# Filler matmuls that keep the TensorE clock warm across the kernel's waits, with a zero operand and two new semaphores

A Trainium2 kernel in raw Bass, reviewed for correctness before it was run.

## The reference

~~~python
import numpy as np
import jax
import jax.numpy as jnp
def _softmax(x, axis=-1):
    return jax.nn.softmax(x, axis=axis)
def _gelu(x):
    return jax.nn.gelu(x, approximate=True)
def _silu(x):
    return jax.nn.silu(x)
def _sigmoid(x):
    return jax.nn.sigmoid(x)
def _layernorm(x, axis=-1, eps=1e-05):
    m = jnp.mean(x, axis=axis, keepdims=True)
    v = jnp.var(x, axis=axis, keepdims=True)
    return (x - m) / jnp.sqrt(v + eps)
def _scatter_add(tgt, idx, src, axis=0):
    return tgt.at[idx].add(src)
def _segment_sum(src, seg, n):
    return jax.ops.segment_sum(src, seg, n)
kernel_name = 'mk_gnn_ffn_d1_gnn_r32_bd2e38'
def setup_inputs(seed: int=0):
    np.random.seed(seed)
    _w = jnp.asarray
    def _rec_inputs():
        import jax
        import jax.numpy as jnp
        _gk = jax.random.key(seed)
        x = -0.0002117 + 1 * jax.random.normal(jax.random.fold_in(_gk, 1), (3125, 256), jnp.float32)
        _s = jax.random.randint(jax.random.fold_in(_gk, 2), (25000,), 0, 3125, jnp.int32)
        _d = jax.random.randint(jax.random.fold_in(_gk, 3), (25000,), 0, 3125, jnp.int32)
        _loop = jnp.arange(3125, dtype=jnp.int32)
        src = jnp.concatenate([_s, _d, _loop])
        dst = jnp.concatenate([_d, _s, _loop])
        _o = jnp.argsort(dst, stable=True)
        src = src[_o]
        dst = dst[_o]
        return (x, src, dst)
    x, src, dst = _rec_inputs()
    def _L0_gnn_setup():
        import jax, jax.numpy as jnp
        import numpy as np
        N_NODES = 3125
        N_EDGES = 100000
        D = 256
        key = jax.random.key(seed)
        ks = jax.random.split(key, 6)
        x = jax.random.normal(ks[0], (N_NODES, D), dtype=jnp.float32)
        edge_src = jax.random.randint(ks[1], (N_EDGES,), 0, N_NODES, dtype=jnp.int32)
        edge_dst = jax.random.randint(ks[2], (N_EDGES,), 0, N_NODES, dtype=jnp.int32)
        w = jnp.ones((1,), dtype=jnp.float32) * 3.0
        W1 = jax.random.normal(ks[3], (64, D), dtype=jnp.float32) * 0.05
        W2 = jax.random.normal(ks[4], (32, 64), dtype=jnp.float32) * 0.1
        W3 = jax.random.normal(ks[5], (D, 32), dtype=jnp.float32) * 0.1
        return {'x': x, 'edge_src': edge_src, 'edge_dst': edge_dst, 'w': w, 'W1': W1, 'W2': W2, 'W3': W3}
    _L0_gnn_all = _L0_gnn_setup()
    _L0_gnn_in = {k: v for k, v in _L0_gnn_all.items() if k in ('w', 'W1', 'W2', 'W3')}
    del _L0_gnn_all
    def _L0_ffn_setup():
        import jax, jax.numpy as jnp
        import numpy as np
        E = 8
        K = 2
        D = 256
        H = 512
        DOUT = 256
        EPS = 1e-05
        key = jax.random.key(seed)
        ks = jax.random.split(key, 9)
        s = 0.02
        return {'x': jax.random.normal(ks[0], (4, 256, D), jnp.float32), 'gamma': 1.0 + 0.05 * jax.random.normal(ks[1], (D,), jnp.float32), 'beta': 0.05 * jax.random.normal(ks[2], (D,), jnp.float32), 'Wr': 0.01 * jax.random.normal(ks[3], (D, E), jnp.float32), 'br': jnp.zeros((E,), jnp.float32), 'W1': s * jax.random.normal(ks[4], (E, D, H), jnp.float32), 'b1': s * jax.random.normal(ks[5], (E, H), jnp.float32), 'W2': s * jax.random.normal(ks[6], (E, H, DOUT), jnp.float32), 'b2': s * jax.random.normal(ks[7], (E, DOUT), jnp.float32)}
    _L0_ffn_all = _L0_ffn_setup()
    _L0_ffn_in = {k: v for k, v in _L0_ffn_all.items() if k in ('gamma', 'beta', 'Wr', 'br', 'W1', 'b1', 'W2', 'b2')}
    del _L0_ffn_all
    return {'x': x, 'src': src, 'dst': dst, 'L0_gnn_w': _L0_gnn_in['w'], 'L0_gnn_W1': _L0_gnn_in['W1'], 'L0_gnn_W2': _L0_gnn_in['W2'], 'L0_gnn_W3': _L0_gnn_in['W3'], 'L0_ffn_gamma': _L0_ffn_in['gamma'], 'L0_ffn_beta': _L0_ffn_in['beta'], 'L0_ffn_Wr': _L0_ffn_in['Wr'], 'L0_ffn_br': _L0_ffn_in['br'], 'L0_ffn_W1': _L0_ffn_in['W1'], 'L0_ffn_b1': _L0_ffn_in['b1'], 'L0_ffn_W2': _L0_ffn_in['W2'], 'L0_ffn_b2': _L0_ffn_in['b2']}
def reference(x, src, dst, L0_gnn_w, L0_gnn_W1, L0_gnn_W2, L0_gnn_W3, L0_ffn_gamma, L0_ffn_beta, L0_ffn_Wr, L0_ffn_br, L0_ffn_W1, L0_ffn_b1, L0_ffn_W2, L0_ffn_b2):
    import jax
    import jax.numpy as jnp
    def _L0_gnn_ref(x, edge_src, edge_dst, w, W1, W2, W3):
        import jax, jax.numpy as jnp
        import numpy as np
        N_NODES = 3125
        N_EDGES = 100000
        D = 256
        agg = jax.ops.segment_sum(x[edge_dst], edge_src, num_segments=N_NODES)
        y = agg + w * x
        h = jax.nn.relu(jnp.einsum('nd,hd->nh', y, W1))
        h = jax.nn.relu(jnp.einsum('nh,gh->ng', h, W2))
        h = jax.nn.relu(jnp.einsum('ng,og->no', h, W3))
        return h + x
    def _L0_ffn_ref(x, gamma, beta, Wr, br, W1, b1, W2, b2):
        import jax, jax.numpy as jnp
        import numpy as np
        E = 8
        K = 2
        D = 256
        H = 512
        DOUT = 256
        EPS = 1e-05
        mu = jnp.mean(x, axis=-1, keepdims=True)
        var = jnp.mean(jnp.square(x - mu), axis=-1, keepdims=True)
        xn = (x - mu) * jax.lax.rsqrt(var + EPS) * gamma + beta
        logits = jnp.einsum('bsd,de->bse', xn, Wr) + br
        top_vals, top_idx = jax.lax.top_k(logits, K)
        w = jax.nn.softmax(top_vals, axis=-1)
        w_full = jnp.einsum('bsk,bske->bse', w, jax.nn.one_hot(top_idx, E, dtype=w.dtype))
        y = jnp.zeros(x.shape[:-1] + (DOUT,), x.dtype)
        for e in range(E):
            h = jax.nn.gelu(jnp.einsum('bsd,dh->bsh', xn, W1[e]) + b1[e], approximate=False)
            y_e = jnp.einsum('bsh,hd->bsd', h, W2[e]) + b2[e]
            y = y + y_e * w_full[..., e, None]
        return y
    x = x + _L0_gnn_ref(_layernorm(x, axis=-1), src, dst, L0_gnn_w, L0_gnn_W1, L0_gnn_W2, L0_gnn_W3)
    x = x + _L0_ffn_ref(_layernorm(x, axis=-1)[None], L0_ffn_gamma, L0_ffn_beta, L0_ffn_Wr, L0_ffn_br, L0_ffn_W1, L0_ffn_b1, L0_ffn_W2, L0_ffn_b2)[0]
    return x
_drawn_inputs = setup_inputs
def setup_inputs(seed=0):
    import zlib
    import numpy as np
    out = dict(_drawn_inputs(seed))
    spreads = {'L0_ffn_br': (0.0, 0.312)}
    factors = {'L0_ffn_gamma': 8.0,
     'L0_ffn_beta': 8.0,
     'L0_ffn_Wr': 3.117,
     'L0_ffn_b1': 22.076,
     'L0_ffn_b2': 8.0}
    for name, (base, spread) in spreads.items():
        noise = np.random.default_rng([zlib.crc32(name.encode()), seed]).standard_normal(out[name].shape)
        drawn = base * np.exp(spread * noise) if base else spread * noise
        out[name] = jnp.asarray(drawn.astype(out[name].dtype))
    for name, factor in factors.items():
        out[name] = (out[name] * factor).astype(out[name].dtype)
    return out
~~~

## The kernel before

This version passed the check below.

Parts that the change does not touch are left out, as marked.

~~~python
from contextlib import ExitStack
import concourse.bass as bass
from concourse import mybir
from concourse.alu_op_type import AluOpType as ALU
F32 = mybir.dt.float32
BF16 = mybir.dt.bfloat16
F16 = mybir.dt.float16
I32 = mybir.dt.int32
ACT = mybir.ActivationFunctionType
AX = mybir.AxisListType
P = 128
N = 3125
E = 53125
D = 256
T = 125
NT = N // T
G = 5
NG = NT // G
F1, F2 = 64, 32
EC = E // T
WD = 5
NQ = T // WD
NW = NT * NQ
CH = P
WC = WD * NT
WC2 = WC + 1
WB = 8
NBUF = 3
NC = -(-NQ // WB)
MAX_ROUNDS = -(-E // CH)
NX = 8
DW = D + 2
H = 512
KD, KH = D // P, H // P
NB = (2 * N + NX * (P - 1)) // P
MIN_QUADS = -(-(-(-2 * N // P)) // 4)
MAX_QUADS = NB // 4
EPS = 1e-5
MAGIC = 12582912.0
HALF_RANGE = 2048
NO_EDGE = -2.0e5
BIG = 3.0e38
def build(nc, x, src, dst, gnn_w, gW1, gW2, gW3, gamma, beta, Wr, br, W1, b1, W2, b2, out):
    ctx = ExitStack()
    with ctx:
        def sb(name, shape, dt, where=ctx, align=32):
            return where.enter_context(nc.sbuf_tensor(name, shape, dt, align_bytes=align))
        def sem(name):
            return ctx.enter_context(nc.semaphore(name))
        def ds(start, size):
            return bass.DynSlice(start, size)
        kl_dram = nc.dram_tensor("edge_key_lo", [E + CH, 2], F32, kind="Internal").ap()
        tok_dram = nc.dram_tensor("token_rows", [N + 1, DW], F32, kind="Internal").ap()
        res = sb("res", [T, NT, D], F32, align=512)
        z = sb("z", [T, NT, F1], F32)
        ident = sb("ident", [P, P], F32)
        iota = sb("iota", [P, P], F32)
        count_up = sb("count_up", [P, P], BF16)
        part = sb("part", [P, 1], F32)
        later = sb("later", [P, P], BF16)
        ones16 = sb("ones16", [P, P], BF16)
        ones = sb("ones", [P, P], F32)
        eps = sb("eps", [P, 1], F32)
        eps2 = sb("eps2", [P, 1], F32)
        zeros16 = sb("zeros16", [1, 512], BF16)
        b1_rows = sb("b1_rows", [NX * KH, P], F32)
        b1T = sb("b1T", [P, NX, KH], F32)
        gW1T = sb("gW1T", [P, KD, F1], F32)
        gW2T = sb("gW2T", [F1, F2], F32)
        gW3T = sb("gW3T", [P, D], F32)
        h2T = sb("h2T", [P, G, T], F32)
        wr_sb = sb("wr_sb", [P, KD, NX], F32)
        wr_gam = sb("wr_gam", [P, KD, NX], F32)
        br_sb = sb("br_sb", [T, NX], F32)
        br_bet = sb("br_bet", [T, NX], F32)
        gamT = sb("gamT", [P, KD], F32)
        betT = sb("betT", [P, KD], F32)
        w_sb = sb("w_sb", [P, 1], F32)
        tile1 = sb("tile1", [T, NT], F32)
        ex_m8 = sb("ex_m8", [T, NT, NX], F32)
        logit = sb("logit", [T, NT, NX], F32)
        zero_row = sb("zero_row", [1, DW], F32)
        tok_id = sb("tok_id", [T, 2, 2], F32)
        quads_before = sb("quads_before", [1, NB], F32)
        top = sb("top", [T, 12, NT], F32)
        key_thr = sb("key_thr", [P, NW], F32)
        dst_thr = sb("dst_thr", [T, NG], F32)
        hi_bias = sb("hi_bias", [P, 3], F32)
        rounds_f = sb("rounds_f", [1, 4], F32)
        rounds_i = sb("rounds_i", [1, 1], I32)
        psum = ctx.enter_context(nc.psum_tensor("psum", [P, 8, 512], F32))
        acc = psum[:, 0:4, :].rearrange("p b c -> p (b c)")
        L = {n: sem("load_" + n) for n in ("dst", "src", "nextrow", "small", "few", "experts")}
        x_in = [sem(f"load_x{g}") for g in range(NG)]
        c_pool, c_dve, c_pe = sem("const_pool"), sem("const_dve"), sem("const_pe")
        c_act, c_more = sem("const_act"), sem("const_more")
        link_dve, link_round, link_late = sem("link_dve"), sem("link_round"), sem("link_late")
        hi_got, kl_ready, kl_stored = sem("hi_got"), sem("kl_ready"), sem("kl_stored")
        crossing, rows_psum, rows_used = sem("crossing"), sem("rows_psum"), sem("rows_used")
        unsorted_dve, unsorted_pe = sem("unsorted_dve"), sem("unsorted_pe")
        start_dve, start_pe, size_dve, size_pe = sem("start_dve"), sem("start_pe"), sem("size_dve"), sem("size_pe")
        idx_ready, got_key = sem("idx_ready"), sem("got_key")
        rounds_ready = sem("rounds_ready")
        gW1_centred, var_ready, std_ready, rstd_ready = sem("gW1_centred"), sem("var_ready"), sem("std_ready"), sem("rstd_ready")
        xT_psum, xT_sb, z_psum, z_sb = sem("xT_psum"), sem("xT_sb"), sem("z_psum"), sem("z_sb")
        res_sum, zhi, zrest, zmid, zsplit = sem("res_sum"), sem("zhi"), sem("zrest"), sem("zmid"), sem("zsplit")
        keyT_psum, keyT_sb = sem("keyT_psum"), sem("keyT_sb")
        onehots, win_psum, win_sb = sem("onehots"), sem("win_psum"), sem("win_sb")
        at_in, applied, cts_pad = [[sem(f"at_in{i}_{k}") for k in range(2)] for i in range(NBUF)], sem("applied"), sem("cts_pad")
        y_ready, yT_psum, yT_sb = sem("y_ready"), sem("yT_psum"), sem("yT_sb")
        h2_psum, h2_sb, h3_psum = sem("h2_psum"), sem("h2_sb"), sem("h3_psum")
        tok_var, tok_std, tok_scale, tok_norm = sem("tok_var"), sem("tok_std"), sem("tok_scale"), sem("tok_norm")
        h3_used = sem("h3_used")
        res_stored, wgt_exp, wgt_ready = sem("res_stored"), sem("wgt_exp"), sem("wgt_ready")
        tok_stored, tokT_psum, tokT_sb = sem("tok_stored"), sem("tokT_psum"), sem("tokT_sb")
# ... lines 116 to 203 left out
        pblk16 = sb("pblk16", [T, 2, NT, 2], BF16, route)
        plane16 = sb("plane16", [T, 2, NT, 2], BF16, route)
        tile16 = sb("tile16", [T, NT, 2], BF16, route)
        pairno16 = sb("pairno16", [T, 2, NT, 2], BF16, route)
        oh_lane = sb("oh_lane", [T, 2, NT, P], BF16, route)
        oh_blk = sb("oh_blk", [T, 2, NT, NB], BF16, route)
        oh_val = sb("oh_val", [T, 2, 2, NT, NB], BF16, route)
# ... lines 211 to 244 left out
        PAIRS = ((0, 2), (2, 4), (4, 5))
        Z_BANK = (7, 0, 1, 2, 4)
        FILLED = [len(range(i, NT, NBUF)) for i in range(NBUF)]
        SHARES = ((0, 6), (6, 12), (12, 18), (18, NT))
        H3 = (6, 7, 0)
        TURN = (1, 2)
        ALL_BUT_LAST = NT - G
        halves = ((0, 3), (3, 5))
        SET = 5
        def at_count(r, i, par, half=1):
            return at_in[par][half], (r * FILLED[par] + i + 1) * 16
        PARTS = ((0, 12), (12, NT))
# ... lines 257 to 269 left out
        def all_blocks(eng, middle, body):
            for b in range(8):
                body(b, b % 4, b // 4, False)
            with eng.Fori(2, middle + 2) as i:
                for j in range(4):
                    body(4 * i + j, j, i, False)
            for j in range(4):
                body(4 * (middle + 2) + j, j, middle + 2, True)
# ... lines 278 to 280 left out
        def _(sp):
            edges_of = {n: v.rearrange("(p c) -> p c", c=EC) for n, v in (("dst", dst), ("src", src))}
            spread(sp, edge_i[:, 0, :], edges_of["dst"], L["dst"])
            spread(sp, edge_i[:, 1, :], edges_of["src"], L["src"])
            sp.dma_start(gW1_sb[:], gW1).then_inc(L["small"], 16)
            sp.dma_start(gW2_sb[:], gW2).then_inc(L["small"], 16)
            sp.dma_start(gW3_sb[:], gW3.rearrange("(a p) f -> p a f", p=P)).then_inc(L["small"], 16)
            sp.dma_start(b1_rows[:], b1.rearrange("e (c p) -> (e c) p", p=P)).then_inc(L["small"], 16)
            sp.dma_start(next_i[0:T - 1, :], edges_of["dst"][1:T, 0:1], allow_slow_non_contiguous=True).then_inc(L["nextrow"], 16)
            load_x(sp, 1)
            load_x(sp, 3)
# ... lines 292 to 302 left out
            with sp.Fori(0, n_rounds) as r:
                def turn(kt, i, par, first=False):
                    sp.wait_ge(win_sb, r * NT * NC + (kt + 1) * NC)
                    sp.nop(nofuse=True)
# ... lines 307 to 322 left out
            for g in range(NG):
                sp.wait_ge(h3_used, (g + 1) * len(H3))
                spread(sp, out_t[:, g * G:(g + 1) * G, :], res[:, g * G:(g + 1) * G, :], res_stored)
            sp.dma_start(tok_dram[N:N + 1, :], zero_row[:]).then_inc(tok_stored, 16)
            for g in range(NG):
                sp.wait_ge(tok_norm, (g + 1) * G)
                sp.wait_ge(wgt_ready, 1 if g < NG - 1 else 2)
                spread(sp, tok_t[:, g * G:(g + 1) * G, :], tok[:, g * G:(g + 1) * G, :], tok_stored)
            def let_scatter(b, j, i, last):
                if not (static(b) and b < 1):
                    rows_of = sp.value_load(landed[0:1, ds(b, 1)], min_val=16, max_val=16 * (MAX_QUADS + 1))
                    sp.wait_ge(scattered[(j - 1) % 4], rows_of)
                    sp.nop(nofuse=True)
                if not (static(b) and b < 2):
                    sp.wait_ge(scattered[(j - 2) % 4], 16 * (i + 1 if j >= 2 else i))
                sp.nop(nofuse=True).then_inc(may_scatter, 1)
            sp.wait_ge(sidx_ready, 1)
            sp.wait_ge(res_stored, 32 * NG)
            all_blocks(sp, middle_quads(sp), let_scatter)
        @block.gpsimd
        def _(pool):
            pool.iota(iota[:], pattern=[[1, P]], base=0, channel_multiplier=0,
                      allow_small_or_imprecise_dtypes=True).then_inc(c_pool, 1)
            pool.iota(part[:], pattern=[[0, 1]], base=0, channel_multiplier=1,
                      allow_small_or_imprecise_dtypes=True).then_inc(c_pool, 1)
            pool.iota(key_thr[:], pattern=[[NT * WD, NW]], base=-NT * HALF_RANGE, channel_multiplier=0,
                      allow_small_or_imprecise_dtypes=True).then_inc(c_pool, 1)
            pool.iota(dst_thr[:], pattern=[[T * WD, NG]], base=-HALF_RANGE, channel_multiplier=WD,
                      allow_small_or_imprecise_dtypes=True).then_inc(c_pool, 1)
            pool.memset(hi_bias[:, 0:1], 0.5 / T - 0.5).then_inc(c_pool, 1)
            pool.memset(hi_bias[:, 1:2], MAGIC).then_inc(c_pool, 1)
            pool.memset(hi_bias[:, 2:3], -MAGIC).then_inc(c_pool, 1)
            pool.memset(ones[:], 1.0).then_inc(c_pool, 1)
            pool.memset(eps[:], EPS).then_inc(c_pool, 1)
            pool.memset(eps2[:], EPS * EPS).then_inc(c_pool, 1)
            pool.memset(pad[:], NO_EDGE).then_inc(c_pool, 1)
            pool.memset(start_f[:, NG:NG + 1], float(E)).then_inc(c_pool, 1)
            pool.memset(gW3T[:], 0.0).then_inc(c_more, 1)
            pool.memset(h2T[:].rearrange("p t n -> p (t n)"), 0.0).then_inc(c_more, 1)
# ... lines 362 to 403 left out
            def block(b, j, i, last):
                pool.wait_ge(index_ready, b + 1)
                pool.nop(nofuse=True)
                if not last:
                    gather_block(b + 4, j, move[:, j, 0:1])
                if not (static(b) and b < 2):
                    scatter_block(b - 2, (j - 2) % 4)
            pool.wait_ge(slots_ready, 1)
# ... lines 412 to 422 left out
        def _(act):
# ... lines 424 to 437 left out
            def copy_xT(g):
                if g >= 2:
                    act.wait_ge(z_psum, g - 1)
                for i, (t0, t1) in enumerate(PAIRS):
                    n, k = (t1 - t0) * KD * T, g * len(PAIRS) + i
                    act.wait_ge(xT_psum, k + 1)
                    act.copy(xT[:, g % 2, i, 0:n], psum[:, 5 + k % 2, 0:n]).then_inc(xT_sb, 1)
# ... lines 445 to 470 left out
            with act.Fori(0, n_rounds) as r:
# ... lines 472 to 475 left out
                def window(kt, par, c):
                    nw = min(WB, NQ - c * WB)
                    nb, wb = (2, WB // 2) if nw == WB else (1, nw)
                    bank = bank_of(c)
                    act.wait_ge(win_psum, 1 + r * NT * NC + kt * NC + c + 1)
                    d0 = c * WB * WD
                    act.copy(cts[:, par, :, d0:d0 + nw * WD].rearrange("p h (b d) -> p b h d", b=nb),
                             psum[:, bank:bank + nb, 0:wb * WC].rearrange("p b (d h) -> p b h d", h=NT)).then_inc(win_sb, 1)
                def tile(kt, i, par):
                    for half in range(2):
# ... lines 486 to 514 left out
            def copy_tokT(g):
                for t in range(G):
                    act.wait_ge(tokT_psum, g * G + t + 1)
                    act.copy(tokT[:, :, t, :], psum[:, TURN[(g * G + t) % len(TURN)], 0:KD * T].rearrange(
                        "p (k n) -> p k n", k=KD)).then_inc(tokT_sb, 1)
            act.wait_ge(L["few"], 80)
# ... lines 521 to 542 left out
            def copy_w1(b, j):
                e = act.value_load(ebi[0:1, ds(b, 1)], min_val=0, max_val=NX - 1)
                if not (static(b) and b < 2):
                    act.wait_ge(up_psum, b - 1)
                act.copy(w1_now[:, j % 2, :, :].rearrange("p k h -> p (k h)"),
                         w1_sb[:, ds(e, 1), :, :].rearrange("p a k h -> p (a k h)")).then_inc(w1_copied, 1)
            copy_w1(0, 0)
            def block(b, j, i, last):
                if not (last and j == 3):
                    copy_w1(b + 1, j + 1)
                act.wait_ge(up_sb, b + 1)
                if not (static(b) and b < 2):
                    act.wait_ge(down_psum, b - 1)
                act.activation(hT[:, j % 2, :, :].rearrange("p k n -> p (k n)"),
                               up[:, j % 2, :, :].rearrange("p k n -> p (k n)"), ACT.Gelu).then_inc(gelu_sb, 1)
            all_blocks(act, middle_quads(act), block)
        @block.tensor
        def _(pe):
            pe.wait_ge(c_dve, 1)
            pe.wait_ge(gW1_centred, 1)
            pe.wait_ge(L["small"], 64)
            for k in range(KD):
                pe.transpose(psum[:, 7, k * F1:(k + 1) * F1], gW1_sb[:, k * P:(k + 1) * P], ident[0:F1, 0:F1])
            pe.transpose(psum[0:F1, 7, 2 * F1:2 * F1 + F2], gW2_sb[:], ident[0:F2, 0:F2])
            for k in range(KD):
                last = pe.transpose(psum[0:F2, 7, 160 + k * P:160 + (k + 1) * P], gW3_sb[:, k, :], ident[:])
            last = pe.transpose(psum[:, 7, 416:416 + NX * KH], b1_rows[:], ident[0:NX * KH, 0:NX * KH])
            last.then_inc(c_pe, 1)
            def turn_x_rows(g):
                pe.wait_ge(x_in[g], 32)
                for i, (t0, t1) in enumerate(PAIRS):
                    n = g * len(PAIRS) + i
                    if n >= 2:
                        pe.wait_ge(xT_sb, n - 1)
                    for t in range(t0, t1):
                        for k in range(KD):
# ... lines 579 to 581 left out
            def first_layer(g):
                for i, (t0, t1) in enumerate(PAIRS):
                    pe.wait_ge(xT_sb, g * len(PAIRS) + i + 1)
                    for t in range(t0, t1):
                        for k in range(KD):
# ... lines 587 to 600 left out
            turn_x_rows(1)
            pe.wait_ge(rows_used, 1)
            pe.wait_ge(unsorted_dve, 1)
            pe.matmul(psum[:, 3, 0:1], ones[0:T, :], inv[:, 2:3], start=True, stop=True).then_inc(unsorted_pe, 1)
            first_layer(1)
            turn_x_rows(2)
            pe.wait_ge(start_dve, 1)
            pe.matmul(psum[0:NG, 3, P:P + T], start_f[:, 0:NG], ident[0:T, 0:T], start=True, stop=True)
            pe.matmul(psum[0:NG, 3, P + T:P + T + 1], start_f[0:1, 1:NG + 1], ident[0:1, 0:1],
                      start=True, stop=True).then_inc(start_pe, 1)
            first_layer(2)
            turn_x_rows(3)
            pe.wait_ge(size_dve, 1)
            pe.matmul(psum[0:1, 3, 0:NG], largest_size[:], ident[0:NG, 0:NG], start=True, stop=True).then_inc(size_pe, 1)
            first_layer(3)
            turn_x_rows(4)
            first_layer(4)
            pe.wait_ge(zhi, NG)
            pe.wait_ge(rounds_ready, 1)
            pe.wait_ge(c_more, 12)
            for b in range(4):
                pe.matmul(psum[:, b, :], ones16[0:1, :], zeros16[:], start=True, stop=True).then_inc(applied, 1)
            for s_ in (applied, win_psum):
                pe.matmul(psum[:, 5, :], ones16[0:1, :], zeros16[:], start=True, stop=True).then_inc(s_, 1)
            pe.wait_ge(zsplit, NG)
            n_rounds = pe.value_load(rounds_i[0:1, 0:1], min_val=1, max_val=MAX_ROUNDS)
            with pe.Fori(0, n_rounds) as r:
                pe.wait_ge(got_key, (r + 1) * 16 * NG)
                for a in range(2):
                    for g in range(NG):
                        last = pe.transpose(psum[:, 4 + 2 * a + g // 4, (g % 4) * T:(g % 4 + 1) * T], gath[:, g, :, a],
                                            ident[0:T, 0:T])
                        if g >= 3:
                            last.then_inc(keyT_psum, 1)
                pe.wait_ge(keyT_sb, (r + 1) * 4)
                def window(kt, par, c, early):
                    if c == 0:
                        pe.wait_ge(onehots, (r * NT + kt + 1) * 4)
                    if not early:
                        pe.wait_ge(win_sb, r * NT * NC + kt * NC + c - 1)
                    for q in range(c * WB, min((c + 1) * WB, NQ)):
                        i = q - c * WB
                        last = pe.matmul(psum[:, bank_of(c) + i // 4, (i % 4) * WC:(i % 4 + 1) * WC],
                                         oh_lo[:, par, q, :], oh_col[:, par, q, 0:WC], start=True, stop=True)
                    last.then_inc(win_psum, 1)
                def apply(kt, i, par, c):
                    if c % 2 == 0:
                        pe.wait_ge(*at_count(r, i, par, c // 2))
                    for h in range(*SHARES[c]):
                        for k in range(3):
                            last = pe.matmul(acc[:, h * F1:(h + 1) * F1], at[0:T, par, h, :],
                                             z3[:, ds(kt, 1), k, :].rearrange("p a f -> p (a f)"),
                                             start=False, stop=True, skip_group_check=True)
                    if c == NC - 1:
                        last.then_inc(applied, 1)
                for kt in range(NBUF):
                    for c in range(NC):
                        window(kt, kt, c, kt == 0 and c < 2)
                        if kt >= 2:
                            apply(kt - 2, 0, kt - 2, c)
                def tile(kt, i, par):
                    for c in range(NC):
                        window(kt, par, c, False)
                        apply(kt - 2, i if par == 2 else i - 1, (par + 1) % NBUF, c)
                later_tiles(pe, tile)
                for kt in (NT - 2, NT - 1):
                    for c in range(NC):
                        apply(kt, kt // NBUF, kt % NBUF, c)
            pe.wait_ge(L["few"], 80)
            def turn_y(g):
                pe.wait_ge(y_ready, g + 1)
                if g >= 1:
                    pe.wait_ge(h2_sb, 2 * g)
                for h, (t0, t1) in enumerate(halves):
                    for t in range(t0, t1):
                        last = pe.transpose(psum[0:F1, 4 + h, (t - t0) * T:(t - t0 + 1) * T], y1[:, g * G + t, :], ident[0:T, 0:T])
                    last.then_inc(yT_psum, 1)
            def second_layer(g):
                for h, (t0, t1) in enumerate(halves):
                    pe.wait_ge(yT_sb, g * 2 + h + 1)
                    pe.matmul(psum[0:F2, 4 + h, 0:(t1 - t0) * T], gW2T[:], y1T[:, t0:t1, :].rearrange("p t n -> p (t n)"),
                              start=True, stop=True).then_inc(h2_psum, 1)
            def third_layer(g):
                for i in range(len(H3)):
                    if g >= 1:
                        pe.wait_ge(h3_used, (g - 1) * len(H3) + i + 1)
                    for t in range(2 * i, min(2 * i + 2, G)):
                        pe.wait_ge(h2_sb, g * 2 + (1 if t < 3 else 2))
                        c = (t % 2) * D
                        last = pe.matmul(psum[0:T, H3[i], c:c + D], h2T[:, t, :], gW3T[:], start=True, stop=True)
                    last.then_inc(h3_psum, 1)
            def turn_tokens(g):
                for t in range(G):
                    i = g * G + t
                    pe.wait_ge(tok_norm, i + 1)
                    if i >= len(TURN):
                        pe.wait_ge(tokT_sb, i + 1 - len(TURN))
                    for k in range(KD):
                        last = pe.transpose(psum[:, TURN[i % len(TURN)], k * T:(k + 1) * T], tok[:, i, k * P:(k + 1) * P], ident[0:T, 0:T])
                    last.then_inc(tokT_psum, 1)
            def logits(g):
                if g == 0:
                    pe.wait_ge(bias_sb, 1)
                if g == NG - 1:
                    pe.wait_ge(logit_sb, 1)
                for t in range(G):
                    pe.wait_ge(tokT_sb, g * G + t + 1)
                    c = P + (g * G + t) * NX
                    for k in range(KD):
                        last = pe.matmul(psum[0:T, 3, c:c + NX], tokT[:, k, t, :], wr_gam[:, k, :], start=(k == 0), stop=(k == KD - 1))
                last.then_inc(logit_psum, 1)
            turn_y(0)
            second_layer(0)
            for k in range(NG + 2):
                if k + 1 < NG:
                    turn_y(k + 1)
                if 0 <= k - 2:
                    logits(k - 2)
                if k == 0:
                    pe.wait_ge(y_ready, NG)
                    pe.wait_ge(wr_ready, 1)
                    for i in range(KD):
                        last = pe.matmul(psum[0:T, 3, P - NX:P], betT[:, i:i + 1].broadcast_to([P, T]), wr_sb[:, i, :],
                                         start=(i == 0), stop=(i == KD - 1))
                    last.then_inc(bias_psum, 1)
                if k < NG:
                    third_layer(k)
                if k + 1 < NG:
                    second_layer(k + 1)
                if 0 <= k - 1 < NG:
                    turn_tokens(k - 1)
            pe.wait_ge(r_dve, 3)
            selv = sel[:].rearrange("p t e -> p (t e)")
            pe.matmul(psum[0:T, 4, 0:NT * NX], later[0:T, 0:T], selv, start=True, stop=True)
            pe.matmul(psum[:, 5, 0:NT * NX], ones16[0:T, :], selv, start=True, stop=True).then_inc(r_pe, 1)
            pe.matmul(psum[:, 6, 0:2 * NB], ones16[0:1, :], zeros16[:, 0:2 * NB], start=True, stop=True)
            for k in range(2):
                pe.wait_ge(pair_oh, k + 1)
                for t in range(NT):
                    last = pe.matmul(psum[:, 6, 0:2 * NB].rearrange("p (v b) -> p v b", v=2), oh_lane[:, k, t, :],
                                     oh_val[:, k, :, t, :], start=False, stop=True, skip_group_check=True)
                last.then_inc(pair_mm, 1)
            pe.wait_ge(L["experts"], 48)
            pe.wait_ge(slots_ready, 1)
            def turn_x(b, j, i):
                pe.wait_ge(xg_in[j], 16 * (i + 1))
                if not (static(b) and b < 2):
                    pe.wait_ge(xgT_sb, b - 1)
                for k in range(KD):
                    last = pe.transpose(psum[:, 6 + j % 2, k * P:(k + 1) * P], xg[:, j, k * P:(k + 1) * P], ident[:])
                last.then_inc(xgT_psum, 1)
            def up_mm(b, j):
                pe.wait_ge(w1_copied, b + 1)
                pe.wait_ge(xgT_sb, b + 1)
                if not (static(b) and b < 2):
                    pe.wait_ge(up_sb, b - 1)
                for c in range(KH):
                    for k in range(KD):
                        last = pe.matmul(psum[:, j % 2, c * P:(c + 1) * P],
                                         w1_now[:, j % 2, k, c * P:(c + 1) * P],
                                         xgT[:, j % 2, k, :], start=(k == 0), stop=(k == KD - 1))
                last.then_inc(up_psum, 1)
            def down_mm(b, j):
                e = pe.value_load(ebi[0:1, ds(b, 1)], min_val=0, max_val=NX - 1)
                pe.wait_ge(gelu_sb, b + 1)
                if not (static(b) and b < 2):
                    pe.wait_ge(down_sb, b - 1)
                for k in range(KH):
# ... lines 769 to 772 left out
            for t in range(2):
                for e in range(NX):
                    last = pe.matmul(psum[:, 2, 0:NB], oh_spare[:, t, e, :], spare_val[:, t, e, :],
                                     start=(t == 0 and e == 0), stop=(t == 1 and e == NX - 1))
            last.then_inc(spare_pe, 1)
            turn_x(0, 0, 0)
            def expert_step(b, j, i, last):
                if not (last and j == 3):
                    turn_x(b + 1, (j + 1) % 4, i if j < 3 else i + 1)
                up_mm(b, j)
                if not (static(b) and b < 1):
                    down_mm(b - 1, (j - 1) % 4)
            middle = middle_quads(pe)
# ... lines 786 to 788 left out
        def _(dve):
# ... lines 790 to 797 left out
            dve.wait_ge(c_pool, 2)
            dve.tensor_scalar(ident[:], iota[:], part[:], None, ALU.is_equal).then_inc(c_dve, 1)
            dve.tensor_scalar(later[:], iota[:], part[:], None, ALU.is_gt).then_inc(c_dve, 1)
            done(dve.memset(one16[:], 1.0))
# ... lines 802 to 804 left out
            dve.wait_ge(c_pool, 12)
            dve.wait_ge(L["dst"], 32)
            done(dve.tensor_scalar(dst16[:, 0:EC], edge_i[:, 0, :], -float(HALF_RANGE), None, ALU.add))
            settle()
# ... lines 809 to 914 left out
            with dve.Fori(0, n_rounds) as r:
# ... lines 916 to 926 left out
                def onehot(kt, par, i):
# ... lines 928 to 931 left out
                    keys = keyT[:, a, ds(kt * NQ + q0, q1 - q0), :]
                    counts = count_up[:, 0:n].rearrange("p (n w) -> p n w", w=2)
                    dve.tensor_tensor(to[:, par, q0:q1, :].rearrange("p q (n w) -> p q n w", w=2),
                                      counts.unsqueeze(1).broadcast_to(shape), keys.unsqueeze(2).broadcast_to(shape),
                                      ALU.is_equal).then_inc(onehots, 1)
                def tile(kt, i, par):
                    dve.wait_ge(win_psum, 1 + r * NT * NC + (kt - 2) * NC)
# ... lines 939 to 957 left out
            def residual_group(g):
                for i in range(len(H3)):
                    dve.wait_ge(h3_psum, g * len(H3) + i + 1)
                    for t in range(2 * i, min(2 * i + 2, G)):
                        c = (t % 2) * D
                        last = dve.scalar_tensor_tensor(res[:, g * G + t, :], psum[0:T, H3[i], c:c + D], 0.0,
                                                        res[:, g * G + t, :], ALU.max, ALU.add)
                    last.then_inc(h3_used, 1)
                dve.wait_ge(h3_used, (g + 1) * len(H3))
            def moments2(g):
                for t in range(g * G, (g + 1) * G):
# ... lines 969 to 990 left out
            def top_two(t0, t1):
# ... lines 992 to 995 left out
                def largest(v, m, a):
                    done(dve.tensor_reduce(m, v, AX.X, ALU.max))
                    settle()
                    done(dve.tensor_tensor(rt[0][:, ts, :], v, over_experts(m), ALU.is_equal))
                    settle()
                    done(dve.tensor_tensor(rt[1][:, ts, :], rt[0][:, ts, :], ex_m8[:, ts, :], ALU.mult))
# ... lines 1002 to 1004 left out
                def chosen(k, a):
                    done(dve.tensor_tensor(mask[:, k, ts, :], ex_m8[:, ts, :], over_experts(a), ALU.is_equal))
                dve.tensor_tensor(logit[:, ts, :], psum[0:T, 3, P + t0 * NX:P + t1 * NX].rearrange("p (t e) -> p t e", e=NX),
                                  br_bet[:].unsqueeze(1).broadcast_to(shape), ALU.add).then_inc(logit_sb, 1)
# ... lines 1009 to 1057 left out
            floor_of(pblk[:], pos[:], 0.5, 1.0 / P)
            def twice(v):
                return v.unsqueeze(len(v.shape)).broadcast_to(list(v.shape) + [2])
            done(dve.tensor_copy(pblk16[:], twice(pblk[:])))
            done(dve.tensor_copy(tile16[:], twice(tile1[:])))
            for k in range(2):
                done(dve.tensor_scalar(pairno16[:, k, :, :], ones[0:T, 0:2 * NT].rearrange("p (t w) -> p t w", w=2),
                                       pair_no[:, k:k + 1], None, ALU.mult))
            done(dve.scalar_tensor_tensor(plane16[:], twice(pblk[:]), -float(P), twice(pos[:]), ALU.mult, ALU.add))
            settle()
            for k in range(2):
                def over(v, n):
                    return v.unsqueeze(2).broadcast_to([T, NT, n // 2, 2])
                def counts(n):
                    return count_up[0:T, 0:n].rearrange("p (n w) -> p n w", w=2).unsqueeze(1).broadcast_to([T, NT, n // 2, 2])
                def halves_of(v):
                    return v.rearrange("p t (n w) -> p t n w", w=2)
                done(dve.tensor_tensor(halves_of(oh_lane[:, k]), counts(P), over(plane16[:, k], P), ALU.is_equal))
                done(dve.tensor_tensor(halves_of(oh_blk[:, k]), counts(NB), over(pblk16[:, k], NB), ALU.is_equal))
                settle()
                done(dve.tensor_tensor(halves_of(oh_val[:, k, 0]), halves_of(oh_blk[:, k]), over(tile16[:], NB), ALU.mult))
                dve.tensor_tensor(halves_of(oh_val[:, k, 1]), halves_of(oh_blk[:, k]), over(pairno16[:, k], NB),
                                  ALU.mult).then_inc(pair_oh, 1)
            done(dve.tensor_tensor(ebt[:], iota[:, 0:NB].unsqueeze(2).broadcast_to([P, NB, NX]),
                                   blk[:, 1, :].unsqueeze(1).broadcast_to([P, NB, NX]), ALU.is_ge))
            settle()
            done(dve.tensor_reduce(ebf[:], ebt[:], AX.X, ALU.add))
            floor_of(quads_f[:, 0:1], blk[0:1, 1, NX - 1:NX], 3.5, 0.25)
            done(dve.tensor_scalar(quads_i[:], quads_f[:, 0:1], -3.0, None, ALU.add))
            settle()
            done(dve.tensor_scalar(ebi[:], ebf[0:1, :], float(NX - 1), None, ALU.min))
            done(dve.memset(moves[:, NB:NB + 6, 0], 0))
            done(dve.memset(moves[:, 0:6, 1], 0))
            done(dve.memset(landed_f[:, 0, :], 1.0))
            settle()
# ... lines 1093 to 1097 left out
            done(dve.scalar_tensor_tensor(slot[:, 3, :], slot[:, 0, :], float(T), slot[:, 2, :], ALU.mult, ALU.add))
            done(dve.tensor_scalar(slot[:, 5, :], slot[:, 0, :], 0.0, None, ALU.is_equal))
            settle()
            done(dve.tensor_scalar(slot[:, 4, :], slot[:, 3, :], -float(T), None, ALU.add))
# ... lines 1102 to 1120 left out
            dve.tensor_tensor(oh_spare[:].rearrange("p t e (n w) -> p (t e) n w", w=2),
                              count_up[0:T, :].rearrange("p (n w) -> p n w", w=2).unsqueeze(1).broadcast_to(shape),
                              spare_lane16[:].unsqueeze(2).broadcast_to(shape), ALU.is_equal).then_inc(spare_dve, 1)
            done(dve.scalar_tensor_tensor(which[:, :, 1], slot[:, 2, :], -2.0, slot[:, 1, :], ALU.mult, ALU.add))
            done(dve.tensor_scalar(unused[:, 0, :], iota[:, 0:NB], blk[:, 1, NX - 1:NX], None, ALU.is_ge))
# ... lines 1126 to 1152 left out
            def copy_x(b, j):
                dve.wait_ge(xgT_psum, b + 1)
                if not (static(b) and b < 2):
                    dve.wait_ge(up_psum, b - 1)
                for k in range(KD):
# ... lines 1158 to 1162 left out
            def mask_weights(b, j):
                if not (static(b) and b < 4):
                    dve.wait_ge(down_sb, b - 3)
                dve.tensor_tensor(w_pair[:, j, :], xg[:, j, D:DW], which[:, ds(b, 1), :].rearrange("p a k -> p (a k)"),
# ... lines 1167 to 1170 left out
            def add_b1(b, j):
                e = dve.value_load(ebi[0:1, ds(b, 1)], min_val=0, max_val=NX - 1)
                dve.wait_ge(up_psum, b + 1)
                if not (static(b) and b < 2):
                    dve.wait_ge(gelu_sb, b - 1)
                dve.tensor_tensor(up[:, j % 2, :, :], psum[:, j % 2, :].rearrange("p (c n) -> p c n", n=P),
                                  b1T[:, ds(e, 1), :].rearrange("p a c -> p (a c)").unsqueeze(2).broadcast_to([P, KH, P]),
                                  ALU.add).then_inc(up_sb, 1)
            def add_b2(b, j, i):
                e = dve.value_load(ebi[0:1, ds(b, 1)], min_val=0, max_val=NX - 1)
                dve.wait_ge(down_psum, b + 1)
                if not (static(b) and b < 4):
                    dve.wait_ge(scattered[j], 16 * i)
                dve.tensor_tensor(yb[:, j, :], psum[:, 4 + j % 2, 0:D], b2_sb[:, ds(e, 1), :].rearrange("p a h -> p (a h)"),
# ... lines 1185 to 1188 left out
            def expert_step(b, j, i, last):
                if not (last and j == 3):
                    copy_x(b + 1, (j + 1) % 4)
                    mask_weights(b + 1, (j + 1) % 4)
                add_b1(b, j)
                if not (last and j == 3):
                    row_weight(b + 1, (j + 1) % 4)
                if not (static(b) and b < 1):
                    add_b2(b - 1, (j - 1) % 4, i if j >= 1 else i - 1)
                next_moves(b + 1, (j + 1) % 4)
# ... lines 1199 to 1206 left out
_INS = ['x', 'src', 'dst', 'L0_gnn_w', 'L0_gnn_W1', 'L0_gnn_W2', 'L0_gnn_W3', 'L0_ffn_gamma', 'L0_ffn_beta',
        'L0_ffn_Wr', 'L0_ffn_br', 'L0_ffn_W1', 'L0_ffn_b1', 'L0_ffn_W2', 'L0_ffn_b2']
_OUTS = [((N, D), 'float32')]
def kernel(**inputs):
# ... lines 1211 to 1213 left out
    from concourse.bass_utils import run_bass_kernel_spmd as _run
    nc = _bacc.Bacc("TRN2", target_bir_lowering=False, num_devices=1)
    arrays, args = {}, []
    for name in _INS:
        a = _np.ascontiguousarray(inputs[name])
        arrays[f"in_{name}_dram"] = a
        args.append(nc.dram_tensor(f"in_{name}_dram", a.shape, _mybir.dt.from_np(a.dtype), kind="ExternalInput").ap())
    for i, (shape, dtype) in enumerate(_OUTS):
        dt = _mybir.dt.from_np(_np.dtype(dtype))
        args.append(nc.dram_tensor(f"out_{i}_dram", shape, dt, kind="ExternalOutput").ap())
# ... lines 1224 to 1227 left out
~~~

## The change

TensorE drops to half clock after a few microseconds of idling, so the change fills its known waits with matmuls of an all-zero bf16 tile. `keep_busy` overwrites a PSUM bank that is free at that moment. `add_nothing` accumulates zero into the aggregation bank while the round loop leaves no bank free. A new semaphore, `lane_ready`, lets TensorE start its filler just before the pair one-hots are complete.

~~~diff
--- before.py
+++ after.py
@@ -62,8 +62,9 @@
         ones = sb("ones", [P, P], F32)
         eps = sb("eps", [P, 1], F32)
         eps2 = sb("eps2", [P, 1], F32)
         zeros16 = sb("zeros16", [1, 512], BF16)
+        idle16 = sb("idle16", [P, 512], BF16)
         b1_rows = sb("b1_rows", [NX * KH, P], F32)
         b1T = sb("b1T", [P, NX, KH], F32)
         gW1T = sb("gW1T", [P, KD, F1], F32)
         gW2T = sb("gW2T", [F1, F2], F32)
@@ -92,8 +93,9 @@
         acc = psum[:, 0:4, :].rearrange("p b c -> p (b c)")
         L = {n: sem("load_" + n) for n in ("dst", "src", "nextrow", "small", "few", "experts")}
         x_in = [sem(f"load_x{g}") for g in range(NG)]
         c_pool, c_dve, c_pe = sem("const_pool"), sem("const_dve"), sem("const_pe")
+        idle_ready, lane_ready = sem("idle_ready"), sem("lane_ready")
         c_act, c_more = sem("const_act"), sem("const_more")
         link_dve, link_round, link_late = sem("link_dve"), sem("link_round"), sem("link_late")
         hi_got, kl_ready, kl_stored = sem("hi_got"), sem("kl_ready"), sem("kl_stored")
         crossing, rows_psum, rows_used = sem("crossing"), sem("rows_psum"), sem("rows_used")
@@ -340,8 +342,9 @@
             sp.wait_ge(res_stored, 32 * NG)
             all_blocks(sp, middle_quads(sp), let_scatter)
         @block.gpsimd
         def _(pool):
+            pool.memset(idle16[:], 0.0).then_inc(idle_ready, 1)
             pool.iota(iota[:], pattern=[[1, P]], base=0, channel_multiplier=0,
                       allow_small_or_imprecise_dtypes=True).then_inc(c_pool, 1)
             pool.iota(part[:], pattern=[[0, 1]], base=0, channel_multiplier=1,
                       allow_small_or_imprecise_dtypes=True).then_inc(c_pool, 1)
@@ -557,8 +560,17 @@
                                up[:, j % 2, :, :].rearrange("p k n -> p (k n)"), ACT.Gelu).then_inc(gelu_sb, 1)
             all_blocks(act, middle_quads(act), block)
         @block.tensor
         def _(pe):
+            def keep_busy(n, bank):
+                for _ in range(n):
+                    pe.matmul(psum[:, bank, :], idle16[:, 0:P], idle16[:], start=True, stop=True)
+            def add_nothing(n):
+                for _ in range(n):
+                    pe.matmul(psum[:, 0, :], idle16[:, 0:P], idle16[:], start=False, stop=True, skip_group_check=True)
+            pe.wait_ge(idle_ready, 1)
+            pe.wait_ge(L["dst"], 32)
+            keep_busy(18, 7)
             pe.wait_ge(c_dve, 1)
             pe.wait_ge(gW1_centred, 1)
             pe.wait_ge(L["small"], 64)
             for k in range(KD):
@@ -614,15 +626,17 @@
             pe.matmul(psum[0:1, 3, 0:NG], largest_size[:], ident[0:NG, 0:NG], start=True, stop=True).then_inc(size_pe, 1)
             first_layer(3)
             turn_x_rows(4)
             first_layer(4)
+            keep_busy(8, 5)
             pe.wait_ge(zhi, NG)
             pe.wait_ge(rounds_ready, 1)
             pe.wait_ge(c_more, 12)
             for b in range(4):
                 pe.matmul(psum[:, b, :], ones16[0:1, :], zeros16[:], start=True, stop=True).then_inc(applied, 1)
             for s_ in (applied, win_psum):
                 pe.matmul(psum[:, 5, :], ones16[0:1, :], zeros16[:], start=True, stop=True).then_inc(s_, 1)
+            keep_busy(6, 5)
             pe.wait_ge(zsplit, NG)
             n_rounds = pe.value_load(rounds_i[0:1, 0:1], min_val=1, max_val=MAX_ROUNDS)
             with pe.Fori(0, n_rounds) as r:
                 pe.wait_ge(got_key, (r + 1) * 16 * NG)
@@ -631,9 +645,11 @@
                         last = pe.transpose(psum[:, 4 + 2 * a + g // 4, (g % 4) * T:(g % 4 + 1) * T], gath[:, g, :, a],
                                             ident[0:T, 0:T])
                         if g >= 3:
                             last.then_inc(keyT_psum, 1)
+                add_nothing(8)
                 pe.wait_ge(keyT_sb, (r + 1) * 4)
+                add_nothing(14)
                 def window(kt, par, c, early):
                     if c == 0:
                         pe.wait_ge(onehots, (r * NT + kt + 1) * 4)
                     if not early:
@@ -657,8 +673,10 @@
                     for c in range(NC):
                         window(kt, kt, c, kt == 0 and c < 2)
                         if kt >= 2:
                             apply(kt - 2, 0, kt - 2, c)
+                    if kt < 2:
+                        add_nothing(8)
                 def tile(kt, i, par):
                     for c in range(NC):
                         window(kt, par, c, False)
                         apply(kt - 2, i if par == 2 else i - 1, (par + 1) % NBUF, c)
@@ -683,8 +701,10 @@
             def third_layer(g):
                 for i in range(len(H3)):
                     if g >= 1:
                         pe.wait_ge(h3_used, (g - 1) * len(H3) + i + 1)
+                    if i == 0 and g < 2:
+                        keep_busy(4, H3[0])
                     for t in range(2 * i, min(2 * i + 2, G)):
                         pe.wait_ge(h2_sb, g * 2 + (1 if t < 3 else 2))
                         c = (t % 2) * D
                         last = pe.matmul(psum[0:T, H3[i], c:c + D], h2T[:, t, :], gW3T[:], start=True, stop=True)
@@ -708,9 +728,11 @@
                     c = P + (g * G + t) * NX
                     for k in range(KD):
                         last = pe.matmul(psum[0:T, 3, c:c + NX], tokT[:, k, t, :], wr_gam[:, k, :], start=(k == 0), stop=(k == KD - 1))
                 last.then_inc(logit_psum, 1)
+            keep_busy(5, 6)
             turn_y(0)
+            keep_busy(3, 6)
             second_layer(0)
             for k in range(NG + 2):
                 if k + 1 < NG:
                     turn_y(k + 1)
@@ -726,23 +748,30 @@
                 if k < NG:
                     third_layer(k)
                 if k + 1 < NG:
                     second_layer(k + 1)
+                if k == NG:
+                    pe.wait_ge(h3_used, NG * len(H3))
+                    keep_busy(10, H3[0])
                 if 0 <= k - 1 < NG:
                     turn_tokens(k - 1)
             pe.wait_ge(r_dve, 3)
             selv = sel[:].rearrange("p t e -> p (t e)")
             pe.matmul(psum[0:T, 4, 0:NT * NX], later[0:T, 0:T], selv, start=True, stop=True)
             pe.matmul(psum[:, 5, 0:NT * NX], ones16[0:T, :], selv, start=True, stop=True).then_inc(r_pe, 1)
             pe.matmul(psum[:, 6, 0:2 * NB], ones16[0:1, :], zeros16[:, 0:2 * NB], start=True, stop=True)
             for k in range(2):
+                pe.wait_ge(lane_ready, k + 1)
+                keep_busy(14, 7)
                 pe.wait_ge(pair_oh, k + 1)
                 for t in range(NT):
                     last = pe.matmul(psum[:, 6, 0:2 * NB].rearrange("p (v b) -> p v b", v=2), oh_lane[:, k, t, :],
                                      oh_val[:, k, :, t, :], start=False, stop=True, skip_group_check=True)
                 last.then_inc(pair_mm, 1)
+            keep_busy(10, 7)
             pe.wait_ge(L["experts"], 48)
             pe.wait_ge(slots_ready, 1)
+            keep_busy(12, 7)
             def turn_x(b, j, i):
                 pe.wait_ge(xg_in[j], 16 * (i + 1))
                 if not (static(b) and b < 2):
                     pe.wait_ge(xgT_sb, b - 1)
@@ -1071,9 +1100,9 @@
                 def counts(n):
                     return count_up[0:T, 0:n].rearrange("p (n w) -> p n w", w=2).unsqueeze(1).broadcast_to([T, NT, n // 2, 2])
                 def halves_of(v):
                     return v.rearrange("p t (n w) -> p t n w", w=2)
-                done(dve.tensor_tensor(halves_of(oh_lane[:, k]), counts(P), over(plane16[:, k], P), ALU.is_equal))
+                dve.tensor_tensor(halves_of(oh_lane[:, k]), counts(P), over(plane16[:, k], P), ALU.is_equal).then_inc(lane_ready, 1)
                 done(dve.tensor_tensor(halves_of(oh_blk[:, k]), counts(NB), over(pblk16[:, k], NB), ALU.is_equal))
                 settle()
                 done(dve.tensor_tensor(halves_of(oh_val[:, k, 0]), halves_of(oh_blk[:, k]), over(tile16[:], NB), ALU.mult))
                 dve.tensor_tensor(halves_of(oh_val[:, k, 1]), halves_of(oh_blk[:, k]), over(pairno16[:, k], NB),
~~~

## The check

The check is the build for the chip, then a run in the instruction-level simulator with its race detector on. The run must end, and the outputs must be finite and agree with the reference within bounds. The ways it can end:

A. it passes
B. a data race: two accesses to the same memory (SBUF, PSUM or DRAM) that nothing orders, a PSUM bank conflict among them
C. a semaphore race: a wait that different increments can meet, or an increment or clear that is not ordered with a wait and can change what the wait sees
D. deadlock or hang: instructions wait on each other for ever, whether the build finds the cycle, the simulator stops, or the run times out
E. NaN or inf turns up in an output or on the way
F. wrong values: finite, but they differ from the reference by more than the check allows
G. a read of memory that was never written or still holds another tile's data, or an access out of bounds
H. the build refuses the kernel: no space, an operand or instruction that the hardware rules do not allow, or a check of the builder such as low-precision accumulation
I. the chip stops the program with an error

## The review, before the run

The risk lies in the PSUM banks the fillers write: each must be free of live data and of readers on other engines.

**Start, bank 7.** `keep_busy(18, 7)` precedes every other TensorE write. The weight transposes follow on the same engine and `c_pe` comes after them. The operand is ordered by `pe.wait_ge(idle_ready, 1)`. `L["dst"]` at 32 is the same threshold VectorE already uses.

**`keep_busy(8, 5)` after `first_layer(4)`.** Bank 5 holds x transposes 12 and 14, which ScalarE reads in `copy_xT`. `first_layer(4)` waits for `xT_sb` up to 4*3+2+1 = 15, so both reads are finished. `Z_BANK` is (7, 0, 1, 2, 4) and does not contain bank 5. The visible routing results of this phase are in bank 3.

**`keep_busy(6, 5)`.** It runs after `win_psum` reaches 1. ScalarE's window copy waits for at least 2, which only a real window matmul, later in TensorE order, can supply. Earlier waiters are not released onto bank 5 by any visible line.

**`add_nothing`, bank 0.** `acc` is banks 0 to 3. The `start=True` zero matmuls cover all 128 partitions and 512 columns, so every written-bit is set. `start=False` then adds 0*0 and the sums are unchanged. Nothing in the loop issues `start=True` on bank 0. The z reads of that bank were already ordered by `zhi` before the zero matmuls. The last `apply` follows all fillers, so readers of `acc` stay ordered.

**`keep_busy(5, 6)` and `keep_busy(3, 6)` around `turn_y(0)`.** This is the place that deserves the least trust, because no wait stands beside it. ScalarE read windows from banks 4 to 7. The chain is the ScalarE copy, `win_sb`, SP's wait for `(kt + 1) * NC`, the DMA, `at_in`, and the final `apply`, which waits on both halves. It covers all four windows of the last tile. `turn_y(0)` already relied on it for banks 4 and 5.

**`third_layer`.** For g=0, bank 6 has been written only by fillers since the windows. For g=1 the filler stands after `h3_used >= 1`, which VectorE raises after both of its reads of bank 6. Real outputs then overwrite with `start=True`.

**k == NG.** The wait is for 15, and five groups of three give exactly 15. `third_layer(4)` was issued at k=4. The following `turn_tokens(4)` waits for `tok_norm` 21, which depends on that residual, so no new cycle arises. Bank 6 is then free.

**Bank 7 around the pair matmuls.** VectorE's last third-layer read of bank 7 is behind `h3_used` = 15. The open accumulation is in bank 6, and by the Trainium skill's PSUM page a `start=True` matmul clears bits only in its own bank. `turn_x` next uses bank 7 in TensorE order.

**`lane_ready`.** The `oh_lane` write leaves the `done`/`settle` account. Its reader is TensorE, which waits for `lane_ready` k+1 itself. VectorE increments once per k, without waiting on TensorE inside that loop, so values 1 and 2 arrive. The two k use different slices of `oh_lane`. Reuse of the route memory is still ordered through TensorE's reads and `pair_mm`. No visible VectorE instruction reads `oh_lane`.

**Deadlock and semaphores.** `idle_ready` and `lane_ready` each have one producer. `c_pool`, `win_psum` and `applied` counts are unchanged, since fillers carry no increment.

**Shapes and numerics.** A [128,128] stationary and [128,512] moving bf16 operand give one 2 KiB bank. Zero times zero is finite, and no `keep_busy` filler lands on live values.

**Space.** `idle16` costs 1 KiB per partition. The visible persistent tensors total roughly 47 KiB. The omitted scopes cannot be summed exactly, so a small build risk remains. Two more semaphores fit the 256 on the core, of which some are reserved.

Chances: A 0.88, B 0.05, C 0.01, D 0.01, E 0.005, F 0.015, G 0.01, H 0.015, I 0.005.

Forecast: A

## The result

The version passed the check. It also gave the right result on a Trainium2 chip.

## Which parts matter

Each of these was run through the same check:

- the change without its part at lines 738 to 1075 (from `pe.wait_ge(pair_oh, k + 1)`) of the kernel before: passed the check

## Why

The fillers in this version never overwrite a value that is still needed. Each one meets a bank that is already free, or adds zero to it.

**Bank 0 in the round loop.** `acc` is banks 0 to 3 and carries sums across rounds. `add_nothing` uses `start=False` there. The earlier matmuls of `ones16[0:1, :]` and `zeros16[:]`, with `start=True`, covered 128 partitions and all 512 columns of each bank. The written-bits are therefore set and zero is added. Using `keep_busy` on bank 0 would have cleared that bank's sums from earlier rounds as soon as a second round ran (not run). In the first round the bank holds only zeros at those places, so such a slip could stay hidden. The final `apply` follows all these fillers in TensorE order, before the last increment of `applied`.

**Bank 5.** After `first_layer(4)`, `xT_sb` has been waited for up to 15, so ScalarE has read transposes 12 and 14. The later `keep_busy(6, 5)` follows the `win_psum` increment to 1. A window copy needs at least 2, and only a later window matmul on TensorE gives that.

**Bank 6 before `turn_y(0)`.** No wait stands beside this filler. The order comes from `win_sb`, SP's wait for `(kt + 1) * NC`, the window DMA, and the `at_in` waits in the last `apply`. Part of that chain is left out above, but the race detector accepted the result.

**Bank 6 in `third_layer`.** At g = 1 the filler stands after `pe.wait_ge(h3_used, (g - 1) * len(H3) + i + 1)`, which is 1, raised after both VectorE reads of that bank. Placed above that wait, nothing shown would have ordered it after those reads (not run).

**Bank 6 at k == NG.** `third_layer(4)` has itself waited only for 10, 11 and 12. Its own output in bank 6 is read before `h3_used` reaches 13. `pe.wait_ge(h3_used, NG * len(H3))` waits for 15, so the bank is free. Without that line the ten fillers could have overwritten the last group's output before VectorE read it (not run). The wait adds no cycle. The matmuls it depends on were issued at k = 4, and `turn_tokens(4)` needs the same residual anyway.

**Pair matmuls.** The open accumulation lies in bank 6 and the fillers use bank 7. Filling bank 6 instead would have erased the first trip's sums on the second trip (not run). The `oh_lane` write has left `done`, but TensorE waits for `lane_ready` at k + 1 before it reads. VectorE raises it once per k, and those two iterations show no wait on TensorE.

**The run with a part left out.** The change without its part at lines 738 to 1075 also passed. That range runs from the pair matmuls on TensorE to the `oh_lane` line on VectorE. The rest of the change thus passes the check without that part, and that part is not what makes the version pass.

**Not settled.** No run isolates any other filler. No timing is shown, so whether the clock stays up is open. The hidden lines, `bank_of` and the readers of `acc` among them, rest on the pass itself.

## On a chip

This version also gave the right result on a Trainium2 chip, so the PSUM collisions and wrong sums that an unordered filler could cause did not show there. No timing is shown. The Trainium skill's page "TensorE: Matmul & The Clock Gate" ties the clock to recent array activity, but nothing shown measures whether these all-zero matmuls keep it warm in this kernel.

## The review in hindsight

The forecast of A was right. What decided it was treating each filler as a write to a named bank, then finding that bank's last reader and the wait that covers it. The counts were worked out with numbers: 15 for `xT_sb`, 1 and 15 for `h3_used`, and at least 2 for the first window copy on `win_psum`. The review also separated the accumulating filler from the overwriting one and checked that the zero matmuls cover all partitions and columns of bank 0.

It named the filler before `turn_y(0)` as the least trusted place, which is fair: its ordering is indirect and partly in lines left out. It closed the point with the chain itself: SP's visible wait for `(kt + 1) * NC` covers all four windows of the last tile, whichever banks the hidden `bank_of` gives them. The added remark that `turn_y(0)` already relied on that chain for banks 4 and 5 does not speak of bank 6, and the first filler stands before the wait for `y_ready` in `turn_y(0)`.

The `lane_ready` step was also sound: it saw that an instruction had left the `done` account and looked for a new wait at the reader. No real flaw stands out.

## What to carry to other kernels

Treat a filler matmul as a real write: name its bank, find the last access to it by another engine, and count the wait that covers that access; then check that the next access by another engine waits for an increment on a matmul, a transpose or a drain that TensorE issues after the filler. In the quadrants of a bank that hold running sums, a filler must leave out the first flag, and where it covers the sums it must accumulate zero and needs the written-bits set, because by the Trainium skill's PSUM page a matmul with the first flag overwrites its output and clears the bits of its whole bank in the quadrants it writes, and a matmul without that flag overwrites where the bit is clear. When an instruction's increment is moved to a new semaphore, check that each reader that relied on the old one now waits on the new one or is ordered after the write in another way.
